# A change to a kernel

A Trainium2 kernel in raw Bass. Each change is traced through the code before it is run; then its result is given, and at the end why.

## The inputs

From the reference program:

~~~python
kernel_name = 'mk_conv_seq_d2_conv_nchw256_r4_0afe26'
~~~

The reference program's inputs, by name, type and shape:

~~~text
x: float32 [16, 64, 56, 56]
L0_conv_qkv_w: float32 [192, 64]
L0_conv_qkv_b: float32 [192]
L0_conv_logit_scale: float32 [8]
L0_conv_bias_table: float32 [169, 8]
L0_conv_rel_index: int32 [49, 49]
L0_conv_proj_w: float32 [64, 64]
L0_conv_proj_b: float32 [64]
L0_conv_gn1_w: float32 [64]
L0_conv_gn1_b: float32 [64]
L0_conv_gn2_w: float32 [64]
L0_conv_gn2_b: float32 [64]
L0_conv_mlp_gn_w: float32 [64]
L0_conv_mlp_gn_b: float32 [64]
L0_conv_mlp_w1: float32 [256, 64]
L0_conv_mlp_b1: float32 [256]
L0_conv_mlp_w2: float32 [64, 256]
L0_conv_mlp_b2: float32 [64]
L1_conv_w_qkv: float32 [192, 64]
L1_conv_w_proj: float32 [64, 64]
~~~

## The kernel

This version passes the check below. Parts that the changes do not touch are left out, as marked.

~~~python
import concourse.bass as bass
from concourse import mybir
from contextlib import ExitStack
IMAGES, CH, RES, WIN = 16, 64, 56, 7
TOKENS = RES * RES
NWIN = (RES // WIN) ** 2
WTOK = WIN * WIN
GROUPS = RES // WIN
GTOK = TOKENS // GROUPS
H0, D0 = 8, 8
H1, D1 = 4, 16
HID = 256
TABLE = (2 * WIN - 1) ** 2
TILES = -(-TOKENS // 128)
PADTOK = TILES * 128
PAIR = 2 * GTOK
PIECES = 6
STACK = PIECES * D1
SHIFT = 3
EXP_UNITS = TILES * 2
STAGES = 2 * H1
HALF = TOKENS // 2
PV_LAG = 2
STAGE_TILES = ((0, -(-TILES // 2)), (-(-TILES // 2), TILES))
MAX_LEAD, MAX_RATE = 120, 2.04
SHIFT_LAG = 4
def maxima_schedule():
    slots, due = [], None
    for stage in range(STAGES):
        count = 0
        for tile in range(*STAGE_TILES[stage % 2]):
            for chunk in range(GROUPS):
                slots.append((stage, tile, chunk))
                count += 1
                if stage > 0 and count == SHIFT_LAG:
                    slots.append((stage - 1, None, None))
    slots.append((STAGES - 1, None, None))
    return slots
MAXIMA = maxima_schedule()
FINAL_UNITS = [(STAGES - 1) * EXP_UNITS + 34 + 3 * i for i in range(4)]
RING = len(MAXIMA)
def maxima_before(unit):
    return min(RING, MAX_LEAD + int(MAX_RATE * unit))
LN100 = 4.605170185988092
def attention_mlp_kernel(nc, x, qkv0, qkv0_b, logit_scale, table, rel_index, proj0, proj0_b, gn1_w, gn1_b,
                         gn2_w, gn2_b, gnm_w, gnm_b, w1, b1, w2, b2, qkv1, proj1,
                         ident, head_sum, head_spread, group_mean, head_mask, rows, out, scratch_bias, scratch_att, scratch_den,
                         scratch_rden):
    f32, bf16, i32 = mybir.dt.float32, mybir.dt.bfloat16, mybir.dt.int32
    ALU, ACT, AX = mybir.AluOpType, mybir.ActivationFunctionType, mybir.AxisListType
    ctx = ExitStack()
    with ctx:
        def sb(name, shape, dt=f32):
            return ctx.enter_context(nc.sbuf_tensor(name, shape, dt))
        def sem(name):
            return ctx.enter_context(nc.semaphore(name))
# ... lines 57 to 71 left out
        scale_raw, minus_half = vec[:, 15:16], vec[:, 16:17]
        pbias = vec[0:CH, 17:18]
        idf = sb("idf", [128, 128])
        idb = sb("idb", [128, 128], bf16)
        hsum = sb("hsum", [128, 32])
        spread = sb("spread", [128, 4, 128])
        gmean = sb("gmean", [CH, CH])
        vmask = sb("vmask", [2 * WTOK, 2 * D0])
        tab = sb("tab", [128, 2, H0])
        bias = sb("bias", [128, H0 * WTOK])
        x_in = sb("x_in", [CH, TOKENS])
        x_w = sb("x_w", [CH, PADTOK])
        T2 = sb("T2", [128, TOKENS])
        T3 = sb("T3", [128, TOKENS])
        T4 = sb("T4", [128, PADTOK])
        z_w = sb("z_w", [CH, PADTOK])
        kmask = sb("kmask", [CH, 2, H0, GTOK])
        SP_ = sb("SPx", [128, 4, PAIR])
        PV_ = sb("PVx", [128, 2, 4, 512])
        VB = sb("VB", [2 * WTOK, 2, 8, 4, 32])
        piece_l = sb("piece_l", [128, TOKENS], bf16)
        pieces = [T2[:, :].bitcast(bf16)[:, 0:TOKENS], T2[:, :].bitcast(bf16)[:, TOKENS:2 * TOKENS], piece_l[:, :]]
        QS = sb("QS", [128, H1, PADTOK], bf16)
        KS = sb("KS", [128, H1, PADTOK], bf16)
        small = sb("small", [128, 256])
        nmt = sb("nmt", [3 * TILES, 128], bf16)
        nmp = sb("nmp", [128, 3 * TILES], bf16)
        o_st = T4[:, 4 * GTOK:6 * GTOK].rearrange("p (a n) -> p a n", a=2)
        Sb = SP_[:, :, :].rearrange("p a n -> p (a n)").rearrange("p (b c n) -> p b c n", b=2, c=4)
        Sb = SP_[:, :, :].rearrange("p (b c) n -> p b (c n)", b=2)
        hid = SP_[:, :, :]
        E = SP_[:, :, :]
        PT = PV_
# ... lines 105 to 112 left out
        nmx, den, rden = small[:, 0:32], small[:, 32:64], small[:, 64:96]
# ... lines 114 to 120 left out
        PS = ctx.enter_context(nc.psum_tensor("PS", [128, 8, 512], f32))
        s_w, s_k = sem("weights_loaded"), sem("scale_loaded")
        s_i0, s_i1, s_i2, s_i3, s_i4, s_i5, s_i6 = (sem(f"setup{i}") for i in range(7))
        s_bd, s_bl = sem("bias_stored"), sem("bias_loaded")
        s_setup = sem("setup_chain")
        s_xin, s_xw, s_x2 = sem("x_loaded"), sem("x_by_windows"), sem("x_twice")
        s_qk, s_sq, s_ssq, s_max, s_root, s_rn, s_xp, s_qn = (sem(n) for n in (
            "qk_product", "qk_squares", "head_sums", "sums_bounded", "norms", "norms_inverted", "norms_spread",
            "qk_normalised"))
        s_km = [sem("kmask_even"), sem("kmask_odd")]
        s_S, s_add, s_sub, s_exp0, s_P, s_V, s_vb = (sem(n) for n in (
            "win_scores", "win_biased", "win_shifted", "win_exps", "win_probs", "win_v", "win_v_blocks"))
        s_T, s_PT, s_PV, s_at, s_pr, s_h1 = (sem(n) for n in (
            "win_transposed", "win_transposed_copied", "win_pv", "win_att", "win_proj", "residual1"))
        s_gq, s_gr, s_pq, s_pw, s_af = (sem(n) for n in (
            "gn_request", "gn_mean", "pow_request", "pow_done", "gn_affine"))
        s_h, s_mi, s_m1, s_hid, s_m2, s_h2, s_z = (sem(n) for n in (
            "h_ready", "mlp_in", "mlp1", "hidden", "mlp2", "residual2", "z_ready"))
        s_gqk, s_ph, s_r, s_pm, s_pl, s_gv, s_va, s_ones = (sem(n) for n in (
            "gqk", "piece_h", "rest", "piece_m", "piece_l", "gv", "v_all_ready", "ones_set"))
        s_st = [sem(f"stacks_loaded{h}") for h in range(H1)]
# ... lines 142 to 145 left out
        s_al, s_dl, s_dr, s_ds, s_rl, s_ao, s_fp, s_fin, s_out = (sem(n) for n in (
            "att_loaded", "den_loaded", "den_inverted", "rden_stored", "rden_loaded", "att_scaled",
            "final_proj", "final", "out_written"))
        s_out = [s_out, sem("out_written2")]
        s_cd, s_ch, s_cf = sem("dve_chain"), sem("dve_head_chain"), sem("dve_final_chain")
        CD = 60
        def wait_apart(eng, semaphore, value):
            value = eng.to_reg(value)
            eng.wait_ge(s_i1, 9)
            eng.wait_ge(semaphore, value)
        block = ctx.enter_context(nc.Block())
        NLOAD = 33
        @block.sync
        def _(sp):
            def load(dst, src, s=s_w):
                sp.dma_start(dst, src).then_inc(s, 16)
            col = lambda v: v.rearrange("(n o) -> n o", o=1)
            load(T3[:, 0:WTOK * WTOK].bitcast(i32), rel_index.rearrange("n m -> (n m)").partition_broadcast(128))
            load(tab[:, 0, :], table[0:128, :])
            load(tab[0:TABLE - 128, 1, :], table[128:TABLE, :])
            load(rows_c, rows)
            load(w_qk0[:], qkv0[:, 0:128])
            load(w_v0[:], qkv0[:, 128:192])
            sp.wait_ge(s_i0, 2)
            for p in range(4):
                load(w_p0[32 * p:32 * p + 16, :], proj0[16 * p:16 * p + 16, :])
            load(w_p0c[:], proj0)
            load(w_1[:], w1)
            load(w_2[:], w2.rearrange("(a p) c -> p a c", a=2))
            load(w_qk1[:], qkv1[:, 0:128])
            load(w_v1[:], qkv1[:, 128:192])
            load(w_p1[:], proj1)
            load(bqk0, col(qkv0_b[0:128]))
# ... lines 179 to 188 left out
            load(spread[:], head_spread)
            load(gmean[:], group_mean)
            load(vmask[:], head_mask)
            for h in range(H0):
                load(scale_raw[CH + D0 * h:CH + D0 * h + D0, :],
                     logit_scale[h:h + 1].partition_broadcast(D0), s_k)
            sp.wait_ge(s_i4, 7)
            sp.dma_start(scratch_bias, T4[0:H0, 0:WTOK * WTOK]).then_inc(s_bd, 16)
            sp.wait_ge(s_bd, 16)
            sp.wait_ge(s_i0, 2)
            for q in range(2):
                sp.dma_start(bias[64 * q:64 * q + WTOK, :].rearrange("n (h m) -> n h m", h=H0),
                             scratch_bias.rearrange("h (n m) -> n h m", n=WTOK)).then_inc((s_bl, s_out[1])[q], 16)
            sp.dma_start(x_in[:], x[0, :, :]).then_inc(s_xin, 16)
            def load_k(t, g):
                sp.wait_ge(s_qn, t * 4 + g // 2 + 1)
                for h in range(H0):
                    sp.dma_start(kmask[D0 * h:D0 * h + D0, g % 2, h, :],
                                 T4[CH + D0 * h:CH + D0 * h + D0, g * GTOK:(g + 1) * GTOK])\
                      .then_inc(s_km[g % 2], 16)
            load_k(0, 0)
            load_k(0, 1)
            with sp.Fori(0, IMAGES) as b:
                sp.wait_ge(s_xw, b * 8 + 8)
                sp.dma_start(x_in[:], x[bass.ds((b + 1) % IMAGES, 1), :, :].rearrange("o c n -> (o c) n"))\
                  .then_inc(s_xin, 16)
                for g in range(2, GROUPS):
                    sp.wait_ge(s_S, b * 8 + g - 1)
                    load_k(b, g)
                sp.wait_ge(s_pl, b * 4 + 4)
                sp.wait_ge(s_pm, b * 4 + 4)
                for h in range(H1):
                    for dst, base, order in ((QS, 0, (0, 0, 1, 1, 0, 2)), (KS, CH, (0, 1, 0, 1, 2, 0))):
                        for j, pc in enumerate(order):
                            sp.dma_start(dst[D1 * j:D1 * j + D1, h, 0:TOKENS],
                                         pieces[pc][base + D1 * h:base + D1 * h + D1, :]).then_inc(s_st[h], 16)
                def shift_rows(stage):
                    t0, t1 = STAGE_TILES[stage % 2]
                    sp.wait_ge(s_mu, b * RING + MAXIMA.index((stage, None, None)) + 1)
                    for pc in range(3):
                        sp.dma_start(QS[STACK + pc:STACK + pc + 1, stage // 2, t0 * 128:t1 * 128]
                                     .rearrange("p (t n) -> p t n", n=128),
                                     nmt[(t1 - t0) * pc:(t1 - t0) * (pc + 1), :]).then_inc(s_sh, 16)
                def store_half(stage):
                    h, half = stage // 2, stage % 2
                    sp.wait_ge(s_o, b * STAGES + stage + 1)
                    for j in range(4):
                        sl = slice(j * GTOK, (j + 1) * GTOK)
                        sp.dma_start(scratch_att[half, h * D1:(h + 1) * D1, sl],
                                     o_st[32 * j:32 * j + D1, half, :]).then_inc(s_od, 16)
                        sp.dma_start(scratch_den[half, h:h + 1, sl],
                                     o_st[32 * j + D1:32 * j + D1 + 1, half, :]).then_inc(s_od, 16)
                    wait_apart(sp, s_od, (b * STAGES + stage + 1) * 128)
                def invert_sums(half):
                    sp.dma_start(dcomp, scratch_den[half, :, :].rearrange("h (a n) -> (h a) n", a=32))\
                      .then_inc(s_dl, 16)
                    sp.dma_start(att[half], scratch_att[half, :, :]).then_inc(s_al, 16)
                    sp.wait_ge(s_dr, b * 2 + half + 1)
                    sp.dma_start(scratch_rden[half, :, :].rearrange("h (a n) -> (h a) n", a=32), rdcomp)\
                      .then_inc(s_ds, 16)
                    sp.wait_ge(s_ds, b * 32 + half * 16 + 16)
                    for h in range(H1):
                        sp.dma_start(inv_sums[half][D1 * h:D1 * h + D1, :],
                                     scratch_rden[half, h, :].partition_broadcast(D1)).then_inc(s_rl, 16)
                def write_out(half):
                    sp.wait_ge(s_fin, b * 8 + 4 * half + 5)
                    sp.dma_start(out[bass.ds(b, 1), :, half * HALF:(half + 1) * HALF]
                                 .rearrange("o c n -> (o c) n"), result[half]).then_inc(s_out[half], 16)
                shift_rows(0)
                for stage in range(STAGES):
                    if stage + 1 < STAGES:
                        shift_rows(stage + 1)
                    store_half(stage)
                    if stage == STAGES - 2:
                        invert_sums(0)
                        write_out(0)
                invert_sums(1)
                load_k(b + 1, 0)
                write_out(1)
                load_k(b + 1, 1)
            sp.wait_ge(s_out[0], 16 * IMAGES)
            sp.wait_ge(s_out[1], 16 * IMAGES + 16)
            for i in range(2):
                sp.wait_ge(s_km[i], 512 * IMAGES + 128)
        @block.gpsimd
        def _(pl):
            nc.gpsimd.memset(w_p0[:], 0.0).then_inc(s_i0, 1)
            nc.gpsimd.memset(bias[:], 0.0).then_inc(s_i0, 1)
            nc.gpsimd.memset(x_w[:], 0.0).then_inc(s_i1, 1)
            nc.gpsimd.memset(kmask[:], 0.0).then_inc(s_i1, 1)
            nc.gpsimd.memset(VB[:], 0.0).then_inc(s_i1, 1)
            nc.gpsimd.memset(z_w[:, TOKENS:PADTOK], 0.0).then_inc(s_i1, 1)
            nc.gpsimd.memset(T4[:, TOKENS:PADTOK], 0.0).then_inc(s_i1, 1)
            nc.gpsimd.memset(QS[:], 0.0).then_inc(s_i1, 1)
            nc.gpsimd.memset(KS[:], 0.0).then_inc(s_i1, 1)
            pl.wait_ge(s_i1, 7)
            nc.gpsimd.memset(KS[STACK:STACK + SHIFT, :, 0:TOKENS], 1.0).then_inc(s_i1, 1)
            pl.wait_ge(s_i1, 8)
            nc.gpsimd.memset(minus_half, -0.5).then_inc(s_i1, 1)
            def reorder(n):
                for g in range(GROUPS):
                    src = x_in[:, g * GTOK:(g + 1) * GTOK].rearrange("c (i w j) -> c w i j", i=WIN, j=WIN)
                    dst = x_w[:, g * GTOK:(g + 1) * GTOK].rearrange("c (w i j) -> c w i j", i=WIN, j=WIN)
                    nc.gpsimd.tensor_copy(dst, src).then_inc(s_xw, 1)
            pl.wait_ge(s_xin, 16)
            reorder(0)
            with pl.Fori(0, IMAGES) as b:
                wait_apart(pl, s_xw, b * 8 + 8)
                for g in range(GROUPS):
                    if g >= 2:
                        wait_apart(pl, s_V, b * 8 + g - 1)
                    src = x_w[:, g * GTOK:(g + 1) * GTOK].rearrange("c (w m) -> c w m", m=WTOK)
                    nc.gpsimd.tensor_copy(x_tw[:, g % 2, :, :, :], src.unsqueeze(2).broadcast_to([CH, 8, 2, WTOK]))\
                      .then_inc(s_x2, 1)
                for i in range(3):
                    pl.wait_ge(s_pq, b * 3 + i + 1)
                    nc.gpsimd.tensor_tensor(gp[:, 0:1], gt[:, 0:1], minus_half[0:CH, :], ALU.pow).then_inc(s_pw, 1)
                wait_apart(pl, s_PV, b * 8 + 8)
                nc.gpsimd.memset(v_all[:, :, :, D1:32], 1.0).then_inc(s_ones, 1)
                wait_apart(pl, s_ones, b * 2 + 1)
                nc.gpsimd.memset(v_all[TOKENS % 128:128, :, TILES - 1, D1:32], 0.0).then_inc(s_ones, 1)
                pl.wait_ge(s_xin, b * 16 + 32)
                wait_apart(pl, s_h1, b * 8 + 8)
                reorder(b + 1)
        @block.scalar
        def _(act):
            def pair(t, c):
                return t[:, c * PAIR:(c + 1) * PAIR].rearrange("p (a n) -> p a n", a=2)
# ... lines 317 to 319 left out
            def square_qk(t):
                for c in range(4):
                    act.wait_ge(s_qk, t * 4 + c + 1)
                    src = PS[:, 2 * (c % 2):2 * (c % 2) + 2, 0:GTOK]
                    nc.scalar.activation(pair(T2, c), src, ACT.Identity, bias=bqk0).then_inc(s_sq, 1)
                    nc.scalar.activation(pair(T3, c), src, ACT.Square, bias=bqk0).then_inc(s_sq, 1)
                for r in range(2):
                    act.wait_ge(s_max, t * 2 + r + 1)
                    sl = slice(r * GTOK, (r + 1) * GTOK)
                    nc.scalar.activation(T3[:, sl], T3[:, sl], ACT.Sqrt).then_inc(s_root, 1)
            square_qk(0)
            with act.Fori(0, IMAGES) as b:
                act.wait_ge(s_out[1], b * 16 + 16)
                for g in range(GROUPS + 1):
                    if g >= 1:
# ... lines 335 to 347 left out
                for src, dst, fn, s, i in ((T3, T3, ACT.Relu, s_h, 0), (T3, T2, ACT.Identity, s_mi, 1)):
                    act.wait_ge(s_af, b * 3 + i + 1)
                    for a in range(2):
                        nc.scalar.activation(dst[0:CH, a * HALF:(a + 1) * HALF], src[0:CH, a * HALF:(a + 1) * HALF],
                                             fn, bias=gB[:, 0:1], scale=gA[:, 0:1]).then_inc(s, 1)
                for c in range(GROUPS):
                    act.wait_ge(s_m1, b * 8 + c + 1)
                    if c >= 2:
                        act.wait_ge(s_m2, b * 8 + c - 1)
                    for e in range(2):
                        nc.scalar.activation(hid[:, 2 * (c % 2) + e, 0:GTOK], PS[:, 2 * (c % 2) + e, 0:GTOK],
                                             ACT.Relu, bias=b1c[e]).then_inc(s_hid, 1)
                act.wait_ge(s_af, b * 3 + 3)
                for a in range(2):
                    nc.scalar.activation(z_w[:, a * HALF:(a + 1) * HALF], T3[0:CH, a * HALF:(a + 1) * HALF],
                                         ACT.Relu, bias=gB[:, 0:1], scale=gA[:, 0:1]).then_inc(s_z, 1)
                for c in range(5):
                    if c < 4:
# ... lines 366 to 371 left out
                for u in range(STAGES * EXP_UNITS):
                    act.wait_ge(s_gs, b * STAGES * EXP_UNITS + u + 1)
                    if u >= 4:
                        act.wait_ge(s_gpv, b * STAGES * EXP_UNITS + u - 3)
                    nc.scalar.activation(E[:, u % 4, :].rearrange("p (a n) -> p a n", a=2),
                                         PS[:, 2 * (u % 2):2 * (u % 2) + 2, 0:GTOK], ACT.Exp,
                                         scale=D1 ** -0.5).then_inc(s_ex, 1)
                act.wait_ge(s_out[0], b * 16 + 16)
                act.wait_ge(s_ao, b * 4 + 2)
                square_qk(b + 1)
        @block.vector
        def _(dve):
            def pair(t, c):
                return t[:, c * PAIR:(c + 1) * PAIR].rearrange("p (a n) -> p a n", a=2)
            dve.wait_ge(s_w, 16 * NLOAD)
            dve.wait_ge(s_k, 16 * H0)
            nc.vector.tensor_scalar(scale_raw[CH:128, :], scale_raw[CH:128, :], LN100, None, ALU.min).then_inc(s_i5, 1)
            nc.vector.memset(qkscale[0:CH, :], 1.0).then_inc(s_setup, 1)
# ... lines 390 to 394 left out
            NB = WTOK * WTOK // 7
            for c in range(7):
                dve.wait_ge(s_i3, c + 1)
                nc.vector.tensor_copy(T4[0:H0, c * NB:(c + 1) * NB], PS[0:H0, c, 0:NB]).then_inc(s_i4, 1)
            dve.wait_ge(s_i3, 8)
            nc.vector.tensor_tensor(pbias, PS[0:CH, 7, 0:1], pb0, ALU.add).then_inc(s_fin, 1)
            dve.wait_ge(s_setup, 2)
            dve.wait_ge(s_fin, 1)
            dve.wait_ge(s_i6, 1)
            dve.wait_ge(s_i1, 9)
            dve.wait_ge(s_bl, 16)
            dve.wait_ge(s_out[1], 16)
            def bound_sums(t):
                for r in range(2):
                    dve.wait_ge(s_ssq, t * 2 + r + 1)
                    nc.vector.tensor_scalar(T3[:, r * GTOK:(r + 1) * GTOK], PS[:, (4, 0)[r], 0:GTOK], 1e-24, None, ALU.max)\
                      .then_inc(s_max, 1)
            def invert_norms(t):
                for r in range(2):
                    sl = slice(r * GTOK, (r + 1) * GTOK)
                    dve.wait_ge(s_root, t * 2 + r + 1)
                    nc.vector.reciprocal(T3[:, sl], T3[:, sl]).then_inc(s_rn, 1)
            def normalise_qk(t, c0, c1):
                for c in range(c0, c1):
                    dve.wait_ge(s_xp, t * 4 + c + 1)
                    bank = 2 * ((c + 1) % 2)
                    nc.vector.scalar_tensor_tensor(out=pair(T4, c), in0=pair(T2, c), scalar=qkscale,
                                                   in1=PS[:, bank:bank + 2, 0:GTOK],
                                                   op0=ALU.mult, op1=ALU.mult).then_inc(s_qn, 1)
            bound_sums(0)
            invert_norms(0)
            normalise_qk(0, 0, 4)
            with dve.Fori(0, IMAGES) as b:
                n = [0]
                def link(ins):
                    n[0] += 1
                    ins.then_inc(s_cd, 1)
                    dve.wait_ge(s_cd, b * CD + n[0])
                def shift(g):
                    S = Sb[:, g % 2, :]
                    S3 = S.rearrange("p (a m) -> p a m", m=WTOK)
                    dve.wait_ge(s_S, b * 8 + g + 1)
                    if g >= 2:
                        dve.wait_ge(s_T, b * 16 + 2 * (g - 1))
                    nc.vector.tensor_tensor(S.rearrange("p (a n) -> p a n", a=4), PS[:, 0:4, 0:GTOK],
                                            bias[:].unsqueeze(1).broadcast_to([128, 4, GTOK]), ALU.add)\
                      .then_inc(s_add, 1)
                    dve.wait_ge(s_add, b * 8 + g + 1)
                    link(nc.vector.tensor_reduce(nmx, S3, op=ALU.max, axis=AX.X, negate=True))
                    nc.vector.tensor_tensor(S3, S3, nmx.unsqueeze(2).broadcast_to([128, 32, WTOK]), ALU.add)\
                      .then_inc(s_sub, 1)
                def v_blocks(g):
                    dve.wait_ge(s_V, b * 8 + g + 1)
                    if g >= 2:
                        dve.wait_ge(s_PV, b * 8 + g - 1)
                    nc.vector.tensor_tensor(VB[:, g % 2, :, :, 0:2 * D0].rearrange("p w q c -> p (w q) c"),
                                            PS[0:2 * WTOK, 6, :].rearrange("p (a c) -> p a c", c=2 * D0),
                                            vmask[:].unsqueeze(1).broadcast_to([2 * WTOK, 32, 2 * D0]), ALU.mult)\
                      .then_inc(s_vb, 1)
                def normalise(g):
                    S3 = Sb[:, g % 2, :].rearrange("p (a m) -> p a m", m=WTOK)
                    dve.wait_ge(s_exp0, b * 8 + g + 1)
                    link(nc.vector.reduce_sum(den, S3, axis=AX.X))
                    link(nc.vector.reciprocal(rden, den))
                    nc.vector.tensor_tensor(S3, S3, rden.unsqueeze(2).broadcast_to([128, 32, WTOK]), ALU.mult)\
                      .then_inc(s_P, 1)
                def residual(g):
                    sl = slice(g * GTOK, (g + 1) * GTOK)
                    dve.wait_ge(s_pr, b * 8 + g + 1)
                    nc.vector.scalar_tensor_tensor(out=T3[0:CH, sl], in0=PS[0:CH, 7, 0:GTOK], scalar=pbias,
                                                   in1=x_w[:, sl], op0=ALU.add, op1=ALU.add).then_inc(s_h1, 1)
                def chunk_stats(g):
                    n[0] += 1
                    nc.vector.bn_stats(stats[:, g, :], T3[0:CH, g * GTOK:(g + 1) * GTOK]).then_inc(s_cd, 1)
# ... lines 469 to 480 left out
                def group_norm(i):
# ... lines 482 to 487 left out
                    nc.vector.scalar_tensor_tensor(out=ge[:, 0:1], in0=gd[:, 0:1], scalar=gd[:, 0:1],
                                                   in1=mv[:, 1:2], op0=ALU.mult, op1=ALU.add).then_inc(s_gq, 1)
                    dve.wait_ge(s_gr, b * 6 + 2 * i + 2)
                    nc.vector.tensor_scalar(gt[:, 0:1], PS[0:CH, 6, 0:1], 1e-5, None, ALU.add).then_inc(s_pq, 1)
                    dve.wait_ge(s_pw, b * 3 + i + 1)
                    link(nc.vector.tensor_tensor(gA[:, 0:1], gp[:, 0:1], gn_w[i], ALU.mult))
# ... lines 494 to 526 left out
                def take_maxima(r0, r1):
                    for r in range(r0, r1):
                        stage, tile, chunk = MAXIMA[r]
                        t0, t1 = STAGE_TILES[stage % 2]
                        dve.wait_ge(s_mx, b * RING + r + 1)
                        if tile is None:
                            if stage > 0:
                                dve.wait_ge(s_sh, (b * STAGES + stage) * 48)
                            nc.vector.tensor_copy(nmt[0:3 * (t1 - t0), :],
                                                  PS[0:3 * (t1 - t0), 5 + r % 3, 0:64].bitcast(bf16)).then_inc(s_mu, 1)
                            continue
                        n_ = tile * GROUPS + chunk
                        nc.vector.reduce_max(mxp[:, n_:n_ + 1], PS[:, 5 + r % 3, 0:GTOK], axis=AX.X).then_inc(s_mu, 1)
                        if (tile, chunk) == (t1 - 1, GROUPS - 1):
                            dve.wait_ge(s_mu, b * RING + r + 1)
                            shift_pieces(stage)
                def shift_pieces(stage):
# ... lines 544 to 546 left out
                    def step(ins):
                        m[0] += 1
                        ins.then_inc(s_ch, 1)
                        dve.wait_ge(s_ch, (b * STAGES + stage) * 5 + m[0])
                    step(nc.vector.tensor_reduce(nm[:, t0:t1], mxp[:, t0 * GROUPS:t1 * GROUPS]
                                                 .rearrange("p (t q) -> p t q", q=GROUPS), op=ALU.max,
# ... lines 553 to 558 left out
                def copy_half(stage):
                    dve.wait_ge(s_gpv, (b * STAGES + stage + 1) * EXP_UNITS)
                    if stage == 0:
                        for k in range(H1):
                            dve.wait_ge(s_st[k], b * 192 + 192)
                    if stage >= 2:
                        dve.wait_ge(s_od, (b * STAGES + stage - 1) * 128)
                    nc.vector.tensor_copy(o_st[:, stage % 2, :], PS[:, 4, 0:GTOK]).then_inc(s_o, 1)
                def invert_sums(half):
                    dve.wait_ge(s_dl, b * 32 + half * 16 + 16)
                    nc.vector.reciprocal(rdcomp, dcomp).then_inc(s_dr, 1)
                def scale_att(half):
                    dve.wait_ge(s_al, b * 32 + half * 16 + 16)
                    dve.wait_ge(s_rl, b * 128 + half * 64 + 64)
                    for c in range(2):
                        sl = slice(c * PAIR, (c + 1) * PAIR)
                        nc.vector.tensor_tensor(att[half][:, sl], att[half][:, sl], inv_sums[half][:, sl], ALU.mult)\
                          .then_inc(s_ao, 1)
                def add_residual(half):
                    for j in range(4):
                        g = 4 * half + j
                        dve.wait_ge(s_fp, b * 8 + g + 1)
                        nc.vector.tensor_tensor(
                            result[half][:, j * GTOK:(j + 1) * GTOK].rearrange("c (i w j) -> c w i j", i=WIN, j=WIN),
                            PS[0:CH, 5 + g % 3, 0:GTOK].rearrange("c (w i j) -> c w i j", i=WIN, j=WIN),
                            z_w[:, g * GTOK:(g + 1) * GTOK].rearrange("c (w i j) -> c w i j", i=WIN, j=WIN),
                            ALU.add).then_inc(s_fin, 1)
                taken = 0
                for stage in range(STAGES):
                    until = maxima_before((stage + 1) * EXP_UNITS + PV_LAG)
                    take_maxima(taken, until)
                    taken = until
                    copy_half(stage)
                    if stage == STAGES - 2:
                        invert_sums(0)
                        scale_att(0)
                        add_residual(0)
                bound_sums(b + 1)
                invert_norms(b + 1)
                invert_sums(1)
                dve.wait_ge(s_od, (b + 1) * STAGES * 128)
                normalise_qk(b + 1, 0, 4)
                scale_att(1)
                add_residual(1)
        @block.tensor
        def _(pe):
            mm = nc.tensor.matmul
# ... lines 606 to 608 left out
            NB = WTOK * WTOK // 7
            for c in range(7):
                sl = slice(c * NB, (c + 1) * NB)
                mm(PS[0:H0, c, 0:NB], tab[:, 0, :], hot[0][:, sl], start=True, stop=False)
                mm(PS[0:H0, c, 0:NB], tab[0:TABLE - 128, 1, :], hot[1][0:TABLE - 128, sl], start=False, stop=True)\
                    .then_inc(s_i3, 1)
            mm(PS[0:CH, 7, 0:1], w_p0c[:], bv0, start=True, stop=True).then_inc(s_i3, 1)
            pe.wait_ge(s_setup, 2)
            pe.wait_ge(s_i4, 7)
            pe.wait_ge(s_i1, 9)
            def product_qk(t):
                for c in range(4):
                    pe.wait_ge(s_xw, t * 8 + 2 * c + 2)
                    if c >= 2:
                        pe.wait_ge(s_sq, t * 8 + 2 * c - 2)
                    for i in range(2):
                        g = 2 * c + i
                        last = mm(PS[:, g % 4, 0:GTOK], w_qk0[:], x_w[:, g * GTOK:(g + 1) * GTOK],
                                  start=True, stop=True)
                    last.then_inc(s_qk, 1)
            def sum_heads(t):
                for r in range(2):
                    pe.wait_ge(s_sq, t * 8 + 4 * r + 4)
                    for j in range(4):
                        g = 4 * r + j
                        last = mm(PS[32 * j:32 * j + 32, (4, 0)[r], 0:GTOK], hsum[:], T3[:, g * GTOK:(g + 1) * GTOK],
                                  start=True, stop=True)
                    last.then_inc(s_ssq, 1)
            def spread_norms(t):
                for c in range(4):
                    pe.wait_ge(s_rn, t * 2 + c // 2 + 1)
                    if c == 1:
                        pe.wait_ge(s_max, t * 2 + 2)
                    if c >= 2:
                        pe.wait_ge(s_qn, t * 4 + c - 1)
                    for i in range(2):
                        g = 2 * c + i
                        last = mm(PS[:, (g + 2) % 4, 0:GTOK], spread[:, g % 4, :],
                                  T3[:, (g // 4) * GTOK:(g // 4 + 1) * GTOK], start=True, stop=True)
                    last.then_inc(s_xp, 1)
            pe.wait_ge(s_fin, 1)
            product_qk(0)
            sum_heads(0)
            spread_norms(0)
            with pe.Fori(0, IMAGES) as b:
                pe.wait_ge(s_fin, b * 8 + 1)
                def scores(g):
                    pe.wait_ge(s_km[g % 2], b * 512 + (g // 2 + 1) * 128)
                    if g == 0:
                        wait_apart(pe, s_qn, b * 4 + 4)
                    else:
                        wait_apart(pe, s_add, b * 8 + g)
                    for w in range(8):
                        q0 = g * GTOK + w * WTOK
                        last = mm(PS[64 * (w % 2):64 * (w % 2) + 64, w // 2, 0:GTOK], T4[0:CH, q0:q0 + 64],
                                  kmask[:, g % 2, :, w * WTOK:(w + 1) * WTOK], start=True, stop=True)
                    last.then_inc(s_S, 1)
                def values(g):
                    if g >= 1:
                        pe.wait_ge(s_vb, b * 8 + g)
                    pe.wait_ge(s_x2, b * 8 + g + 1)
                    for w in range(8):
                        last = mm(PS[0:2 * WTOK, 6, w * CH:(w + 1) * CH],
                                  x_tw[:, g % 2, w, :, :].rearrange("c a m -> c (a m)"), w_v0[:],
                                  start=True, stop=True)
                    last.then_inc(s_V, 1)
                def transpose(g, half):
                    pe.wait_ge(s_P, b * 8 + g + 1)
                    if 2 * g + half >= 1:
                        pe.wait_ge(s_PT, b * 16 + 2 * g + half)
                    for p in range(2):
                        for q in range(4):
                            c0 = (2 * half + p) * GTOK + q * 2 * WTOK
                            last = nc.tensor.transpose(PS[0:2 * WTOK, 4 + p, q * 128:(q + 1) * 128],
                                                       Sb[:, g % 2, c0:c0 + 2 * WTOK], idf[:])
                    last.then_inc(s_T, 1)
                def attend(g):
                    pe.wait_ge(s_vb, b * 8 + g + 1)
                    if g >= 1:
                        pe.wait_ge(s_h1, b * 8 + g)
                    for w in range(8):
                        if w % 4 == 0:
                            pe.wait_ge(s_PT, b * 16 + 2 * g + w // 4 + 1)
                        for q in range(4):
                            c0 = q * 128 + 64 * (w % 2)
                            last = mm(PS[32 * q:32 * q + 32, 7, w * WTOK:(w + 1) * WTOK], VB[:, g % 2, w, q, :],
                                      PT[0:2 * WTOK, g % 2, w // 2, c0:c0 + WTOK], start=True, stop=True)
                    last.then_inc(s_PV, 1)
                def project(g):
                    pe.wait_ge(s_at, b * 8 + g + 1)
                    mm(PS[0:CH, 7, 0:GTOK], w_p0[:], T2[:, g * GTOK:(g + 1) * GTOK], start=True, stop=True)\
                        .then_inc(s_pr, 1)
# ... lines 701 to 712 left out
                def group_mean_of(i):
                    wait_apart(pe, s_gq, b * 6 + 2 * i + 1)
                    mm(PS[0:CH, 6, 0:1], gmean[:], mv[:, 0:1], start=True, stop=True).then_inc(s_gr, 1)
                    wait_apart(pe, s_gq, b * 6 + 2 * i + 2)
                    mm(PS[0:CH, 6, 0:1], gmean[:], ge[:, 0:1], start=True, stop=True).then_inc(s_gr, 1)
                group_mean_of(0)
                group_mean_of(1)
# ... lines 720 to 767 left out
                def project_att(g):
                    if g >= 3:
                        pe.wait_ge(s_fin, b * 8 + g - 1)
                    wait_apart(pe, s_ao, b * 4 + g // 2 + 1)
                    mm(PS[0:CH, 5 + g % 3, 0:GTOK], w_p1[:], att[g // 4][:, (g % 4) * GTOK:(g % 4 + 1) * GTOK],
                       start=True, stop=True).then_inc(s_fp, 1)
                pe.wait_ge(s_r, b * 4 + 4)
                pe.wait_ge(s_va, b * 2 + 2)
# ... lines 776 to 778 left out
                for u in range(STAGES * EXP_UNITS + PV_LAG):
                    until = maxima_before(u + 1)
                    if u < STAGES * EXP_UNITS:
                        stage, kt, i = u // EXP_UNITS, (u % EXP_UNITS) // 2, u % 2
                        h, half = stage // 2, stage % 2
                        if kt == 0 and i == 0:
                            pe.wait_ge(s_sh, (b * STAGES + stage) * 48 + 48)
                        if u >= 2:
                            pe.wait_ge(s_ex, b * STAGES * EXP_UNITS + u - 1)
                        for j in range(2):
                            c = 4 * half + 2 * i + j
                            last = mm(PS[:, 2 * (u % 2) + j, 0:GTOK],
                                      KS[0:STACK + SHIFT, h, kt * 128:(kt + 1) * 128],
                                      QS[0:STACK + SHIFT, h, c * GTOK:(c + 1) * GTOK], start=True, stop=True)
                        last.then_inc(s_gs, 1)
                    maxima(done, max(done, until - 1))
                    if u >= PV_LAG:
                        k = u - PV_LAG
                        stage, kt, i = k // EXP_UNITS, (k % EXP_UNITS) // 2, k % 2
                        pe.wait_ge(s_ex, b * STAGES * EXP_UNITS + k + 1)
                        if k % EXP_UNITS == 0 and stage > 0:
                            pe.wait_ge(s_o, b * STAGES + stage)
                        for j in range(2):
                            q0 = 32 * (2 * i + j)
                            last = mm(PS[q0:q0 + 32, 4, 0:GTOK], v_all[:, stage // 2, kt, :],
                                      E[:, k % 4, j * GTOK:(j + 1) * GTOK], start=(kt == 0), stop=(kt == TILES - 1))
                        last.then_inc(s_gpv, 1)
                    maxima(max(done, until - 1), until)
                    done = until
                    if u in FINAL_UNITS:
                        project_att(FINAL_UNITS.index(u))
                product_qk(b + 1)
                pe.wait_ge(s_o, (b + 1) * STAGES)
                sum_heads(b + 1)
                spread_norms(b + 1)
                for g in range(4, GROUPS):
                    project_att(g)
def constants():
    import numpy as np
    head = np.arange(128) // D0
    group = np.arange(CH) // 4
    mask = np.repeat(np.arange(2), WTOK)[:, None] == np.repeat(np.arange(2), D0)[None, :]
    return {
        "ident": np.eye(128, dtype=np.float32),
        "head_sum": (head[:, None] == np.arange(32)[None, :]).astype(np.float32),
        "head_spread": (np.arange(128)[:, None, None] == 32 * np.arange(4)[None, :, None]
                        + head[None, None, :]).astype(np.float32),
        "group_mean": (group[:, None] == group[None, :]).astype(np.float32) / 4,
        "head_mask": mask.astype(np.float32),
        "rows": np.stack([np.arange(128), np.arange(128) + 128], 1).astype(np.float32),
    }
_ORDER = ["x", "qkv_w", "qkv_b", "logit_scale", "bias_table", "rel_index", "proj_w", "proj_b", "gn1_w", "gn1_b",
          "gn2_w", "gn2_b", "mlp_gn_w", "mlp_gn_b", "mlp_w1", "mlp_b1", "mlp_w2", "mlp_b2"]
_TRANSPOSED = {"qkv_w", "proj_w", "mlp_w1", "mlp_w2"}
def kernel(**inputs):
    import numpy as np
    import concourse.bacc as bacc
    from concourse.bass_utils import run_bass_kernel_spmd as run
    given = {"x": np.asarray(inputs["x"]).reshape(IMAGES, CH, TOKENS)}
# ... lines 838 to 845 left out
    for name, a in given.items():
        a = np.ascontiguousarray(a)
        arrays["in_" + name] = a
        args.append(nc.dram_tensor("in_" + name, a.shape, mybir.dt.from_np(a.dtype), kind="ExternalInput").ap())
    f32 = mybir.dt.float32
    args.append(nc.dram_tensor("out_0", [IMAGES, CH, TOKENS], f32, kind="ExternalOutput").ap())
    for name, shape in (("scratch_bias", [H0, WTOK * WTOK]), ("scratch_att", [2, CH, HALF]),
                        ("scratch_den", [2, H1, HALF]), ("scratch_rden", [2, H1, HALF])):
        args.append(nc.dram_tensor(name, shape, f32, kind="Internal").ap())
# ... lines 855 to 859 left out
~~~

## The check

Each version is built for the chip and then run in the instruction-level simulator with its race detector on. The run must end, and the outputs must be finite and agree with the reference within bounds. A version can fail by a data race, a semaphore race, a deadlock, NaN or inf, wrong values, a read of memory that it has not written, or a refusal by the build. The simulator fills memory that was never written with NaN and refuses most reads of bytes that still belong to an earlier tile.

## Change 1, to the kernel above

~~~diff
--- before.py
+++ after.py
@@ -20,10 +20,11 @@
 EXP_UNITS = TILES * 2
 STAGES = 2 * H1
 HALF = TOKENS // 2
+EARLY = 2
 PV_LAG = 2
 STAGE_TILES = ((0, -(-TILES // 2)), (-(-TILES // 2), TILES))
 MAX_LEAD, MAX_RATE = 120, 2.04
-SHIFT_LAG = 4
+SHIFT_LAG = 6
 def maxima_schedule():
     slots, due = [], None
     for stage in range(STAGES):
@@ -44,7 +45,8 @@
 LN100 = 4.605170185988092
 def attention_mlp_kernel(nc, x, qkv0, qkv0_b, logit_scale, table, rel_index, proj0, proj0_b, gn1_w, gn1_b,
                          gn2_w, gn2_b, gnm_w, gnm_b, w1, b1, w2, b2, qkv1, proj1,
-                         ident, head_sum, head_spread, group_mean, head_mask, rows, out, scratch_bias, scratch_att, scratch_den,
+                         ident, head_sum, head_spread, group_mean, head_mask, query_ident, rows,
+                         out, scratch_bias, scratch_att, scratch_den,
                          scratch_rden):
     f32, bf16, i32 = mybir.dt.float32, mybir.dt.bfloat16, mybir.dt.int32
     ALU, ACT, AX = mybir.AluOpType, mybir.ActivationFunctionType, mybir.AxisListType
@@ -78,14 +80,13 @@
         gmean = sb("gmean", [CH, CH])
         vmask = sb("vmask", [2 * WTOK, 2 * D0])
         tab = sb("tab", [128, 2, H0])
-        bias = sb("bias", [128, H0 * WTOK])
         x_in = sb("x_in", [CH, TOKENS])
         x_w = sb("x_w", [CH, PADTOK])
         T2 = sb("T2", [128, TOKENS])
         T3 = sb("T3", [128, TOKENS])
         T4 = sb("T4", [128, PADTOK])
         z_w = sb("z_w", [CH, PADTOK])
-        kmask = sb("kmask", [CH, 2, H0, GTOK])
+        kmask = sb("kmask", [128, 2, H0, GTOK])
         SP_ = sb("SPx", [128, 4, PAIR])
         PV_ = sb("PVx", [128, 2, 4, 512])
         VB = sb("VB", [2 * WTOK, 2, 8, 4, 32])
@@ -128,8 +129,9 @@
             "qk_product", "qk_squares", "head_sums", "sums_bounded", "norms", "norms_inverted", "norms_spread",
             "qk_normalised"))
         s_km = [sem("kmask_even"), sem("kmask_odd")]
-        s_S, s_add, s_sub, s_exp0, s_P, s_V, s_vb = (sem(n) for n in (
-            "win_scores", "win_biased", "win_shifted", "win_exps", "win_probs", "win_v", "win_v_blocks"))
+        s_id = [sem("queries_even"), sem("queries_odd")]
+        s_S, s_sub, s_exp0, s_P, s_V, s_vb = (sem(n) for n in (
+            "win_scores", "win_shifted", "win_exps", "win_probs", "win_v", "win_v_blocks"))
         s_T, s_PT, s_PV, s_at, s_pr, s_h1 = (sem(n) for n in (
             "win_transposed", "win_transposed_copied", "win_pv", "win_att", "win_proj", "residual1"))
         s_gq, s_gr, s_pq, s_pw, s_af = (sem(n) for n in (
@@ -166,7 +168,7 @@
             load(rows_c, rows)
             load(w_qk0[:], qkv0[:, 0:128])
             load(w_v0[:], qkv0[:, 128:192])
-            sp.wait_ge(s_i0, 2)
+            sp.wait_ge(s_i0, 1)
             for p in range(4):
                 load(w_p0[32 * p:32 * p + 16, :], proj0[16 * p:16 * p + 16, :])
             load(w_p0c[:], proj0)
@@ -195,10 +197,12 @@
             sp.wait_ge(s_i4, 7)
             sp.dma_start(scratch_bias, T4[0:H0, 0:WTOK * WTOK]).then_inc(s_bd, 16)
             sp.wait_ge(s_bd, 16)
-            sp.wait_ge(s_i0, 2)
-            for q in range(2):
-                sp.dma_start(bias[64 * q:64 * q + WTOK, :].rearrange("n (h m) -> n h m", h=H0),
-                             scratch_bias.rearrange("h (n m) -> n h m", n=WTOK)).then_inc((s_bl, s_out[1])[q], 16)
+            sp.wait_ge(s_i1, 9)
+            for slot in range(2):
+                for w in range(8):
+                    sp.dma_start(kmask[CH:CH + WTOK, slot, :, w * WTOK:(w + 1) * WTOK],
+                                 scratch_bias.rearrange("h (n m) -> n h m", n=WTOK))\
+                      .then_inc(s_out[1] if (slot, w) == (1, 7) else s_bl, 16)
             sp.dma_start(x_in[:], x[0, :, :]).then_inc(s_xin, 16)
             def load_k(t, g):
                 sp.wait_ge(s_qn, t * 4 + g // 2 + 1)
@@ -206,8 +210,12 @@
                     sp.dma_start(kmask[D0 * h:D0 * h + D0, g % 2, h, :],
                                  T4[CH + D0 * h:CH + D0 * h + D0, g * GTOK:(g + 1) * GTOK])\
                       .then_inc(s_km[g % 2], 16)
-            load_k(0, 0)
-            load_k(0, 1)
+            def set_queries(t, g):
+                sp.wait_ge(s_km[g % 2], t * 512 + (g // 2 + 1) * 128)
+                sp.dma_start(T4[CH:CH + WTOK, g * GTOK:(g + 1) * GTOK], query_ident).then_inc(s_id[g % 2], 16)
+            for g in range(2):
+                load_k(0, g)
+                set_queries(0, g)
             with sp.Fori(0, IMAGES) as b:
                 sp.wait_ge(s_xw, b * 8 + 8)
                 sp.dma_start(x_in[:], x[bass.ds((b + 1) % IMAGES, 1), :, :].rearrange("o c n -> (o c) n"))\
@@ -215,6 +223,7 @@
                 for g in range(2, GROUPS):
                     sp.wait_ge(s_S, b * 8 + g - 1)
                     load_k(b, g)
+                    set_queries(b, g)
                 sp.wait_ge(s_pl, b * 4 + 4)
                 sp.wait_ge(s_pm, b * 4 + 4)
                 for h in range(H1):
@@ -264,16 +273,17 @@
                         write_out(0)
                 invert_sums(1)
                 load_k(b + 1, 0)
+                set_queries(b + 1, 0)
                 write_out(1)
                 load_k(b + 1, 1)
+                set_queries(b + 1, 1)
             sp.wait_ge(s_out[0], 16 * IMAGES)
             sp.wait_ge(s_out[1], 16 * IMAGES + 16)
             for i in range(2):
-                sp.wait_ge(s_km[i], 512 * IMAGES + 128)
+                sp.wait_ge(s_id[i], 64 * IMAGES + 16)
         @block.gpsimd
         def _(pl):
             nc.gpsimd.memset(w_p0[:], 0.0).then_inc(s_i0, 1)
-            nc.gpsimd.memset(bias[:], 0.0).then_inc(s_i0, 1)
             nc.gpsimd.memset(x_w[:], 0.0).then_inc(s_i1, 1)
             nc.gpsimd.memset(kmask[:], 0.0).then_inc(s_i1, 1)
             nc.gpsimd.memset(VB[:], 0.0).then_inc(s_i1, 1)
@@ -402,7 +412,7 @@
             dve.wait_ge(s_fin, 1)
             dve.wait_ge(s_i6, 1)
             dve.wait_ge(s_i1, 9)
-            dve.wait_ge(s_bl, 16)
+            dve.wait_ge(s_bd, 16)
             dve.wait_ge(s_out[1], 16)
             def bound_sums(t):
                 for r in range(2):
@@ -431,17 +441,14 @@
                     ins.then_inc(s_cd, 1)
                     dve.wait_ge(s_cd, b * CD + n[0])
                 def shift(g):
-                    S = Sb[:, g % 2, :]
-                    S3 = S.rearrange("p (a m) -> p a m", m=WTOK)
+                    scores = PS[:, 0:4, 0:GTOK].rearrange("p a (h m) -> p a h m", m=WTOK)
+                    nmx4 = nmx.rearrange("p (a h) -> p a h", a=4)
                     dve.wait_ge(s_S, b * 8 + g + 1)
+                    link(nc.vector.tensor_reduce(nmx4, scores, op=ALU.max, axis=AX.X, negate=True))
                     if g >= 2:
                         dve.wait_ge(s_T, b * 16 + 2 * (g - 1))
-                    nc.vector.tensor_tensor(S.rearrange("p (a n) -> p a n", a=4), PS[:, 0:4, 0:GTOK],
-                                            bias[:].unsqueeze(1).broadcast_to([128, 4, GTOK]), ALU.add)\
-                      .then_inc(s_add, 1)
-                    dve.wait_ge(s_add, b * 8 + g + 1)
-                    link(nc.vector.tensor_reduce(nmx, S3, op=ALU.max, axis=AX.X, negate=True))
-                    nc.vector.tensor_tensor(S3, S3, nmx.unsqueeze(2).broadcast_to([128, 32, WTOK]), ALU.add)\
+                    nc.vector.tensor_tensor(Sb[:, g % 2, :].rearrange("p (a h m) -> p a h m", a=4, m=WTOK), scores,
+                                            nmx4.unsqueeze(3).broadcast_to([128, 4, H0, WTOK]), ALU.add)\
                       .then_inc(s_sub, 1)
                 def v_blocks(g):
                     dve.wait_ge(s_V, b * 8 + g + 1)
@@ -585,7 +592,7 @@
                             ALU.add).then_inc(s_fin, 1)
                 taken = 0
                 for stage in range(STAGES):
-                    until = maxima_before((stage + 1) * EXP_UNITS + PV_LAG)
+                    until = maxima_before((stage + 1) * EXP_UNITS + PV_LAG) - EARLY * (stage < STAGES - 2)
                     take_maxima(taken, until)
                     taken = until
                     copy_half(stage)
@@ -593,6 +600,7 @@
                         invert_sums(0)
                         scale_att(0)
                         add_residual(0)
+                take_maxima(taken, RING)
                 bound_sums(b + 1)
                 invert_norms(b + 1)
                 invert_sums(1)
@@ -647,21 +655,23 @@
                                   T3[:, (g // 4) * GTOK:(g // 4 + 1) * GTOK], start=True, stop=True)
                     last.then_inc(s_xp, 1)
             pe.wait_ge(s_fin, 1)
+            pe.wait_ge(s_bl, 240)
+            pe.wait_ge(s_out[1], 16)
             product_qk(0)
             sum_heads(0)
             spread_norms(0)
             with pe.Fori(0, IMAGES) as b:
                 pe.wait_ge(s_fin, b * 8 + 1)
                 def scores(g):
-                    pe.wait_ge(s_km[g % 2], b * 512 + (g // 2 + 1) * 128)
+                    pe.wait_ge(s_id[g % 2], b * 64 + (g // 2 + 1) * 16)
                     if g == 0:
                         wait_apart(pe, s_qn, b * 4 + 4)
                     else:
-                        wait_apart(pe, s_add, b * 8 + g)
+                        wait_apart(pe, s_sub, b * 8 + g)
                     for w in range(8):
                         q0 = g * GTOK + w * WTOK
-                        last = mm(PS[64 * (w % 2):64 * (w % 2) + 64, w // 2, 0:GTOK], T4[0:CH, q0:q0 + 64],
-                                  kmask[:, g % 2, :, w * WTOK:(w + 1) * WTOK], start=True, stop=True)
+                        last = mm(PS[64 * (w % 2):64 * (w % 2) + 64, w // 2, 0:GTOK], T4[0:CH + WTOK, q0:q0 + 64],
+                                  kmask[0:CH + WTOK, g % 2, :, w * WTOK:(w + 1) * WTOK], start=True, stop=True)
                     last.then_inc(s_S, 1)
                 def values(g):
                     if g >= 1:
@@ -825,6 +835,7 @@
                         + head[None, None, :]).astype(np.float32),
         "group_mean": (group[:, None] == group[None, :]).astype(np.float32) / 4,
         "head_mask": mask.astype(np.float32),
+        "query_ident": np.tile(np.eye(WTOK, dtype=np.float32), (1, RES // WIN)),
         "rows": np.stack([np.arange(128), np.arange(128) + 128], 1).astype(np.float32),
     }
 _ORDER = ["x", "qkv_w", "qkv_b", "logit_scale", "bias_table", "rel_index", "proj_w", "proj_b", "gn1_w", "gn1_b",
~~~

### Trace

1. The hunks in order.
   - Constants: `EARLY = 2` is added, and `SHIFT_LAG` goes from 4 to 6 (`MAXIMA` order).
   - Signature: `query_ident` is added.
   - SBUF: `bias` is removed, and `kmask` goes from CH to 128 partitions.
   - Semaphores: `s_id[2]` is added, and `s_add` is removed.
   - SP setup: `s_i0` is awaited at 1. Sixteen bias DMAs now go into `kmask[64:113]`, counted on `s_bl` and `s_out[1]`.
   - SP: `set_queries` writes `T4[64:113, g*392:(g+1)*392]`. It is called after each `load_k`, and the closing wait moves to `s_id`.
   - GpSimd: the memset of `bias` is removed.
   - DVE: the setup wait moves from `s_bl` to `s_bd`, `shift` reads PSUM twice, `take_maxima` stops 2 earlier, and a tail `take_maxima(taken, RING)` is added.
   - PE: waits on `s_bl` 240 and `s_out[1]` 16 are added. `scores` contracts 113 rows and waits on `s_id` and `s_sub`.
   - Constants dictionary: `query_ident` is [49, 392].

2. `SHIFT_LAG` and `EARLY`. `TILES` is 25, so even stages have 13*8 = 104 chunks and odd stages 96. `RING` is 4*200 + 8 = 808. `shift_rows(1)` needs slot (1, None, None), at index 104 + 97 + 6 = 207, so a count of 208. Before `copy_half(0)`, DVE takes min(808, 120 + int(2.04*52)) - 2 = 224, which covers it. For stage 2 the need is about 313 and DVE has 328 - 2 = 326. For stage 5, `shift_rows(6)` needs about 717 and DVE has 736 - 2 = 734. For stage 6, all 808 are taken because `EARLY` is not applied. The tail call is empty.

3. Can `EARLY` stall PE before `s_gpv` reaches the value `copy_half` needs? At u = 51, `until` is 226. PE issues `maxima(done, until - 1)` and then the last PV of stage 0. DVE needs 224 maxima, all of which precede that PV. After it, `copy_half(0)` runs and DVE resumes. The body of `maxima` is left out; with the three banks `5 + r % 3` the printed counts show no cycle.

4. Setup. `s_i0` now has one producer, the memset of `w_p0`, so 1 is right. The bias DMAs wait for `s_i1` 9, which covers the memset of `kmask`. They write rows 64 to 112, while `load_k` writes rows 0 to 63. Fifteen of the sixteen count on `s_bl`, 15*16 = 240, and the last on `s_out[1]`, 16. PE waits for both, so all the bias rows have landed before the first `scores`. DVE's `s_bd` wait protects the staged table in `T4[0:8]`, read by the store.

5. Operands. The stationary operand is `T4[0:113, q0:q0 + 64]`, and the moving one is `kmask[0:113, slot, :, 49 columns]`, 8*49 = 392 columns. Output is 64 partitions by 392 fp32, 1568 bytes, inside one bank. Both operands start at partition 0. The dictionary places `query_ident` before `rows`, as the signature does; the body of `kernel` is partly left out. Removing `bias` frees space.

6. `shift` on DVE. `reduce(g)` overwrites `nmx`, which `sub(g-1)` reads. `scores(g)` waits for `s_sub` at b*8 + g, and `reduce(g)` waits for `s_S`, so `sub(g-1)` is complete. The reduce is linked before the subtraction. The same `s_sub` wait keeps PE out of banks 0 to 3 until the last PSUM read. `s_T` still guards the write to `Sb` slot g % 2.

7. `load_k` against `set_queries` in one group. `load_k(t, g)` reads k from `T4[64:128, g*392:...]`, and `set_queries` overwrites rows 64 to 112 of those columns. It first waits for `s_km[g % 2]` at t*512 + (g//2 + 1)*128. For (0,0) that is 128, the eight DMAs times 16. For (0,2) it is 256, and the last of image 0, (0,6), is 512. The Trainium skill's DMA page says the full count means the data has landed, so the k reads are over.

8. Who reads the columns that `set_queries` writes? `scores(g)` reads `T4[0:CH + WTOK, q0:q0 + 64]` with `q0 = g * GTOK + w * WTOK`. The window is 49 tokens but the slice is 64. For w = 7 and g = 0, q0 = 343 and the read covers columns 343 to 406. Columns 392 to 406 belong to group 1. Before the change the read stopped at row 63, while SP never wrote `T4`. Now rows 64 to 112 of those 15 columns are read, and `set_queries(0, 1)` writes rows 64 to 112 of columns 392 to 783. The overlap is 49 partitions by 15 columns.

9. Does a wait order these two? `scores(0)` waits for `s_id[0]` at 16 and `s_qn` at 4. `set_queries(0, 1)` increments `s_id[1]`, not awaited until `scores(1)`. On SP, the sequence is `set_queries(0, 0)`, `load_k(0, 1)`, a wait for `s_km[1]` at 128, then the DMA; none of these waits for `s_S`. Nothing makes SP wait for `scores(0)`, and nothing makes `scores(0)` wait for the second DMA. The two new PE waits, `s_bl` and `s_out[1]`, concern only the bias.

10. A middle trip. `load_k(b, 4)` waits for `s_S` at b*8 + 3, which says `scores(2)` is done. `set_queries(b, 4)` then writes columns 1568 to 1959. `scores(3)` waits for `s_id[1]` at b*64 + 32, which is group 3's DMA, and for `s_sub` at b*8 + 3. Its w = 7 read is columns 1519 to 1582, so it overlaps columns 1568 to 1582 of group 4. SP allows the write as soon as `scores(2)` is done, so write and read are again unordered. For g = 7 the read covers 3087 to 3150, where the tail from 3136 is the zeroed pad that `set_queries` does not write. That trip is clean, but g = 0 to 6 are not.

11. Does the overlap change a kept value? The 15 extra stationary columns feed score rows 49 to 63 of each 64-row half. `attend` takes `c0:c0 + WTOK`, 49 of them, so the extra rows are dropped. The contents are either finite k or identity. Hence no NaN or wrong value follows from this, but the conflicting accesses to SBUF remain, and the race detector is on.
   
12. Remaining points. At the tail, `load_k(b + 1, 0)` and its query write follow `s_qn`; the final `s_id` wait, 64*16 + 16 = 1040, matches four DMAs per parity per image plus the first. One parity's next DMA is gated by `s_S` from a PE trip already past its `s_id` wait, so counts do not mix.

13. Weighing. Schedule, counts, bias loads and `shift` hold. The fault met first is the read by `scores(0)`, w = 7, of `T4[64:113, 392:407]` against the DMA of `set_queries(0, 1)`, with no ordering edge on any schedule; it repeats for g up to 6. The results would probably be finite and right, so the expected failure is a data race.

Verdict before the run: it fails with a data race (chance of passing: 6 in 100).

### Result

The version failed with a data race.

~~~text
RaceCondition: Single-core race (core 0)
WRITE(T4) without proper synchronization with prior op READ(T4) which is PE instruction #47, but this WRITE is only synchronized with PE instructions through #33. The current op is SDMA packets on HWDGE queue of SP (qSPDynamicHW) engines 0,1,2,3,4,5,6 (#76 on engine 0).
Prior Instruction I-13845 :  PE Matmult out=[dt.float32@PS_set+263680:[[4096, 64], [1, 392]]] in=[dt.float32@kmask_set+343:[[6272, 113], [392, 8], [1, 49]], dt.float32@T4_set+343:[[3200, 113], [1, 64]]] start_tensor_calc=True stop_tensor_calc=True tile_size=(128, 64) tile_position=(0, 64)  update:S[win_scores]++1
Current Instruction I-136 :  SP DMACopy wait:S[kmask_odd]>=128 out=[dt.float32@T4_set+205192:[[3200, 49], [1, 392]]] in=[dt.float32@in_query_ident_set:[[392, 49], [1, 392]]] queue=qSPDynamicHW mode=Copy oob_is_err=True cce_op=AluOpType.bypass single_packet=False ant_dge_precooked=True  update:S[queries_odd]+=16
~~~

## Trying a fix

Steps 8 to 10 found it. Matmul I-13845, `T4_set+343:[[3200, 113], [1, 64]]`, is window 7 of `scores(0)`; I-136, waiting only on `kmask_odd` 128, is `set_queries(0, 1)`. Reading 49 stationary columns keeps each group's reads inside its own columns and the prefetch unhindered.

~~~diff
--- before.py
+++ after.py
@@ -671,5 +671,5 @@
                     for w in range(8):
                         q0 = g * GTOK + w * WTOK
-                        last = mm(PS[64 * (w % 2):64 * (w % 2) + 64, w // 2, 0:GTOK], T4[0:CH + WTOK, q0:q0 + 64],
+                        last = mm(PS[64 * (w % 2):64 * (w % 2) + WTOK, w // 2, 0:GTOK], T4[0:CH + WTOK, q0:q0 + WTOK],
                                   kmask[0:CH + WTOK, g % 2, :, w * WTOK:(w + 1) * WTOK], start=True, stop=True)
                     last.then_inc(s_S, 1)
~~~

Window 7 now ends at the group's last column, so group g reads only columns covered by its own `s_id` wait. The new risk is that `shift` still reads 128 partitions: rows 49 to 63 and 113 to 127 keep what `spread_norms` wrote to banks 0 to 3, finite and ordered, and `attend` drops them. A refusal of 49 output rows or a fault in left-out lines is possible but less likely. Chance of passing: 82 in 100.

The patched version passed the check.

The run confirms that 49 stationary columns remove the conflict and that the stale rows read by `shift` did no harm in the simulator; the patched version was not run on a chip. The patch cures the fault by removing the shared bytes. It adds no wait and gives up no overlap, though windows 0 to 6 are narrowed although they stayed inside their group. No other printed per-group slice of `T4` overruns its group.

## Why change 1 failed

The rule that decides the case comes from the message: an SBUF write needs an ordering edge from an earlier read of the same bytes, whatever becomes of the value read.

In the passing kernel the read stopped at row 63, and no printed SP line names `T4` as a destination.

A chip would likely keep its results (not run): the extra columns feed only score rows 49 to 63 of each half, and `attend` takes `c0:c0 + WTOK`. Both possible contents, k or identity, are finite.

The trace in hindsight. The forecast was right, by the real cause. Steps 8 and 9 decided it, and the message names their pair.

Recounted and holding: 808 slots, 208, 313 and 717 maxima needed, 224, 326 and 734 taken, 240 on `s_bl`, 1568 bytes, columns 1519 to 1582 for g = 3, and 1040 at the end.

Step 3 rested partly on the left-out `maxima`, and step 5 on the left-out part of `kernel`. The patched version keeps `EARLY` and `query_ident` as they are, so the simulator accepts both. Step 11's harmless values were not run apart from the race. Step 8's clause that SP never wrote `T4` before the change goes beyond the printed code, since `att`, `dcomp` and `inv_sums`, which SP writes, are defined in left-out lines; the verdict does not rest on it. Step 12's gate by `s_S` holds only within an image: the last `s_S` wait of an image covers `scores(5)`, and the next image's first two query DMAs follow `s_qn`, which PE's later `spread_norms(b + 1)` leads to, so the counts still do not mix.

To carry over. When an operand's slice is wider than the data it needs, check every write to the extra bytes for an ordering edge with the read, even if what is computed from those bytes is discarded. Adding partitions to such an operand, as here, adds extra bytes that other writes may touch.
